# A change to a kernel

A Trainium2 kernel in Tile. Each change is traced through the code before it is run; then its result is given, and at the end why.

## The inputs

From the reference program:

~~~python
kernel_name = 'mk_gnn_preln_d2_gnn_r8_7d0ddf'
~~~

The reference program's inputs, by name, type and shape:

~~~text
x: float32 [1250, 1024]
src: int32 [41250]
dst: int32 [41250]
edge_type_2: int32 [41250]
L0_gnn_ln_weight: float32 [1024]
L0_gnn_W_rel: float32 [2, 1024, 286]
L0_gnn_W_root: float32 [1024, 286]
L0_gnn_conv_bias: float32 [286]
L0_gnn_wo_weight: float32 [286, 1024]
L1_gnn_W: float32 [1024, 1024]
L1_gnn_a: float32 [1, 2048]
~~~

## The kernel

This version passes the check below. Parts that the changes do not touch are left out, as marked.

~~~python
from contextlib import ExitStack
import concourse.bass as bass
import concourse.tile as tile
from concourse import mybir
from concourse.masks import make_identity
from concourse._compat import with_exitstack
F32 = mybir.dt.float32
F16 = mybir.dt.float16
BF16 = mybir.dt.bfloat16
I32 = mybir.dt.int32
U16 = mybir.dt.uint16
AF = mybir.ActivationFunctionType
ALU = mybir.AluOpType
AX = mybir.AxisListType
PSUM = bass.MemoryType.PSUM
def _bcast_rows(ap, n_part, width, offset=0):
    return bass.AP(tensor=ap.tensor, offset=ap.offset + offset, ap=[[0, n_part], [1, width]])
F32R = mybir.dt.float32r
# ... lines 19 to 29 stand in the diff
    nc = tc.nc
    ctx = out_ctx
    N, D = x.shape
    E = src.shape[0]
    F = w_root.shape[1]
    P = 125
    T = N // P
    NCH = E // P
    QP = 110
    J = NCH // QP
    U = 8
    KD = D // 128
    WY = 3 * F + 2
    HALF = 3 * F // 2
    SPLIT = [(0, 417), (417, 834), (834, 1250)]
    FB = [(0, 128), (128, 256), (256, F)]
    xs = [t_[:P] for t_ in xs_full]
    cnt = cnt_raw.bitcast(U16)[:P, :T * 2 * N].rearrange("p (t r n) -> p t r n", t=T, r=2)
    lnw = const.tile([128, KD], F32, name="lnw_g")
    bias = const.tile([P, F], F32, name="bias_g")
    wpool_ctx = ExitStack()
    wo_p = wpool_ctx.enter_context(tc.tile_pool(name="wo_p", bufs=1, side="right"))
    wcat = [w[:, :3 * F] for w in wt]
    wo_sb = wo_p.tile([128, 3, D], F32, name="wo_g")
    with ExitStack() as ec:
        ep = ec.enter_context(tc.tile_pool(name="ep", bufs=1))
        eraw = ep.tile([QP, 3, J * P], I32, name="eraw")
        for i, (a, eng) in enumerate(((dst, nc.sync), (src, nc.scalar), (etype, nc.gpsimd))):
            eng.dma_start(eraw[:, i, :], a.rearrange("(q e) -> q e", q=QP))
        lnw_row = ep.tile([KD, 128], F32, name="lnw_row")
        nc.scalar.dma_start(lnw_row, ln_w.rearrange("(k p) -> k p", p=128))
        nc.scalar.dma_start(bias, _bcast_rows(conv_bias, P, F))
        for t in range(T):
            nc.sync.dma_start(xs[t], x[t * P:(t + 1) * P, :])
        for i, w in enumerate((w_root, w_rel[0], w_rel[1])):
            for k in range(KD):
                nc.scalar.dma_start(wcat[k][:, i * F:(i + 1) * F], w[k * 128:(k + 1) * 128, :])
        for i, (f0, f1) in enumerate(FB):
            nc.gpsimd.dma_start(wo_sb[:f1 - f0, i, :], wo[f0:f1, :])
        dstf = ep.tile([QP, J, P], F32, name="dstf")
        nc.vector.tensor_copy(dstf, eraw[:, 0, :].rearrange("q (j e) -> q j e", j=J))
        ef = ep.tile([QP, 2, J, P], F32, name="ef")
        nc.vector.scalar_tensor_tensor(
            ef[:, 0], eraw[:, 2, :].rearrange("q (j e) -> q j e", j=J), float(N), dstf,
            op0=ALU.mult, op1=ALU.add,
        )
        nc.vector.tensor_copy(ef[:, 1], eraw[:, 1, :].rearrange("q (j e) -> q j e", j=J))
        meta = ep.tile([P, NCH + U, 2], F32, name="meta")
        nc.vector.memset(meta[:, NCH:, :], -4.0 * N)
        nodes = ep.tile([P, N], F16, name="nodes")
        nc.gpsimd.iota(nodes, pattern=[[1, N]], base=0, channel_multiplier=0,
                       allow_small_or_imprecise_dtypes=True)
        keys = ep.tile([P, T, 2, 128], F16, name="keys")
        nc.gpsimd.iota(keys, pattern=[[P, T], [N, 2], [1, 128]], base=-N, channel_multiplier=0,
                       allow_small_or_imprecise_dtypes=True)
        first_node = ep.tile([QP, T, J], F32, name="first_node")
        nc.gpsimd.iota(first_node, pattern=[[P, T], [0, J]], base=0, channel_multiplier=0,
                       allow_small_or_imprecise_dtypes=True)
        chunk_no = ep.tile([QP, J], F32, name="chunk_no")
        nc.gpsimd.iota(chunk_no, pattern=[[1, J]], base=1, channel_multiplier=J,
                       allow_small_or_imprecise_dtypes=True)
        chunk_back = ep.tile([QP, J], F32, name="chunk_back")
        nc.vector.tensor_scalar(chunk_back, chunk_no, -1.0, float(NCH + 1), op0=ALU.mult, op1=ALU.add)
        lo = ep.tile([QP, J], F32, name="lo")
        nc.vector.tensor_reduce(lo, dstf, AX.X, ALU.min)
        nc.vector.tensor_scalar_add(lo, lo, -float(P))
        hi = ep.tile([QP, J], F32, name="hi")
        nc.vector.tensor_reduce(hi, dstf, AX.X, ALU.max)
        hit = ep.tile([QP, T, J], F32, name="hit")
        nc.vector.tensor_tensor(hit, first_node, lo[:, None, :].to_broadcast([QP, T, J]), ALU.is_gt)
        hit2 = ep.tile([QP, T, J], F32, name="hit2")
        nc.vector.tensor_tensor(hit2, first_node, hi[:, None, :].to_broadcast([QP, T, J]), ALU.is_le)
        nc.vector.tensor_mul(hit, hit, hit2)
        ends = ep.tile([QP, 2, T, J], F32, name="ends")
        for i, c in enumerate((chunk_back, chunk_no)):
            nc.vector.tensor_mul(ends[:, i], hit, c[:, None, :].to_broadcast([QP, T, J]))
        ends_q = ep.tile([QP, 2 * T], F32, name="ends_q")
        nc.vector.tensor_reduce(ends_q, ends.rearrange("q i t j -> q (i t) j"), AX.X, ALU.max)
        bounds = ep.tile([1, 2, T], I32, name="bounds")
        with tc.tile_pool(name="eps", bufs=2, space=PSUM) as eps:
            for i in range(2):
                for j in range(J):
                    pt = eps.tile([128, 128], F32, name="pt")
                    nc.tensor.transpose(pt[:P, :QP], ef[:, i, j, :], ident[:QP, :QP])
                    nc.vector.tensor_scalar_add(
                        meta[:, j:NCH:J, i], pt[:P, :QP], -float(N) if i == 0 else 0.0
# ... lines 116 to 140 left out
        for t in range(T):
# ... lines 142 to 145 left out
            with tc.For_i(begin, end, U) as c:
                cur = cur_p.tile([P, U, 2], F32, name="cur")
                nc.vector.tensor_copy(cur, meta[:, bass.ds(c, U), :])
                for u in range(U):
                    hot_d = hot_p.tile([P, 2, 128], BF16, name="hot_d")
                    nc.vector.tensor_scalar(hot_d, keys[:, t], cur[:, u, 0:1], None, op0=ALU.is_equal)
                    hot_s = hot_p.tile([P, N], BF16, name="hot_s")
# ... lines 153 to 161 left out
    yh = ctx.enter_context(tc.tile_pool(name="yh", bufs=1))
# ... lines 163 to 234 left out
    with tc.tile_pool(name="work2", bufs=1) as work:
        def by_src(t, _):
            both = []
            for r in range(2):
                cf = work.tile([P, N], F32, name="cf", bufs=1)
# ... lines 240 to 286 left out
    n_al = const.tile([P, T], F32, name="n_al")
    n_ar = const.tile([P, T], F32, name="n_ar")
# ... lines 289 to 341 left out
            ex = work.tile([P, D], F32, name="ex")
            nc.vector.tensor_scalar_min(ex, hp, 0.0)
            nc.scalar.activation(ex, ex, AF.Exp)
            nc.vector.scalar_tensor_tensor(ex, ex, -1.0, xs[s], op0=ALU.add, op1=ALU.add)
            nc.vector.scalar_tensor_tensor(ex, hp, 0.0, ex, op0=ALU.max, op1=ALU.add)
            nc.sync.dma_start(out[s * P:(s + 1) * P, :], ex)
        in_stages(weights, sums)
def fast_arm(tc, ctx, edges, firsts, w_root, conv_bias, wo, w_gat, a_gat, out,
             ident, eps5, eps6, lnw, const, big, wt, wcat, bias, xs, cnt_raw,
             meta, keys, lows, hot_ck, ck, firsts_at, n_odd, iota_lo, iota_key, iota_ck, loads):
    nc = tc.nc
    D = w_gat.shape[0]
    F = w_root.shape[1]
    KD = D // 128
    HF = F // 2
    FB = [(0, 128), (128, 256)]
    YW = T * 64 + D // 2 + 1
    cnt = cnt_raw.rearrange("p (h r n) -> p h r n", h=T, r=2)
    cnt_w = cnt_raw.rearrange("p (c n) -> p c n", n=NPAD)
    yh = ctx.enter_context(tc.tile_pool(name="yh", bufs=1))
    ps = ctx.enter_context(tc.tile_pool(name="ps", bufs=2, space=PSUM))
    sm = ctx.enter_context(tc.tile_pool(name="sm", bufs=4))
    def small(name):
        return sm.tile([128, 1], F32, name=name)
    def bank(name, dtype=F32):
        return ps.tile([128, 4, 128], dtype, name=name, tag="tp", bufs=3)
    def own_bank(name):
        return ps.tile([128, 4, 128], F32, name=name, tag="own", bufs=1)
    def norm_relu(work, xt, n):
        st = sm.tile([128, 2, 6], F32, name="st")
        for i in range(2):
            nc.vector.bn_stats(st[:n, i, :], xt[:n, i * 512:(i + 1) * 512])
        mv = sm.tile([128, 2], F32, name="mv")
        nc.vector.bn_aggr(mv[:n], st[:n])
        rstd = small("rstd")
        nc.scalar.activation(rstd[:n], mv[:n, 1:2], AF.Sqrt, bias=eps5[:n], scale=1.0)
        nc.vector.reciprocal(rstd[:n], rstd[:n])
        nmr = small("nmr")
        nc.vector.scalar_tensor_tensor(nmr[:n], mv[:n, 0:1], -1.0, rstd[:n], op0=ALU.mult, op1=ALU.mult)
        h = work.tile([128, T * 128], F32, name="h")[:, :D]
        nc.scalar.activation(h[:n], xt[:n], AF.Relu, bias=nmr[:n], scale=rstd[:n])
        return h
    def transposed(work, h, n, turn):
        hT = work.tile([128, KD, 128], F32, name="hT", bufs=2)
        for g in range(KD // 4):
            pt = bank("tp")
            for i in range(4):
                k = 4 * g + i
                nc.tensor.transpose(pt[:, i, :n], h[:n, k * 128:(k + 1) * 128], ident[:n, :n])
            o = hT[:, 4 * g:4 * g + 4, :n]
            if (g + turn) % 2 == 0:
                nc.scalar.activation(o, pt[:, :, :n], AF.Copy)
            else:
                nc.vector.tensor_copy(o, pt[:, :, :n])
        return hT
    y0s, ybs = {}, {}
    with ExitStack() as c1:
        hot = c1.enter_context(tc.tile_pool(name="hot", bufs=5))
        room = [yh.tile([128, YW], F32, name=f"room{t}", tag=f"yh{t}") for t in (9, 8, 7)]
        rows = room[0][:, :3 * NG * J].bitcast(I32).rearrange("p (i q j) -> p i q j", i=3, j=J)
        raw = rows[:PE_]
        first = firsts_at[:PE_]
        idle = own_bank("idle")
        for _ in range(12):
            nc.tensor.matmul(idle[:, 0, :], ident, ident, start=True, stop=True)
        loads(0)
        nc.sync.dma_start(rows, edges)
        nc.sync.dma_start(firsts_at, _bcast_rows(firsts, 128, NG))
        loads(1)
        work = c1.enter_context(tc.tile_pool(name="work1", bufs=2))
        c1.enter_context(tc.manual_schedule(
            engines={mybir.EngineType.PE, mybir.EngineType.DVE, mybir.EngineType.Activation}))
        los = {}
        def low_hots(q):
            los[q // 2] = hot.tile([PE_, 128, 2 * J], BF16, name="lo", bufs=2)
            nc.vector.tensor_tensor(
                los[q // 2], iota_lo,
                lows[:, q:q + 2, :].rearrange("p q j -> p (q j)")[:, None, :].to_broadcast([PE_, 128, 2 * J]),
                ALU.is_equal,
            )
# ... lines 422 to 433 stand in the diff
                    last = los[(q - 1) // 2][:, :, ((q - 1) % 2) * J + J - 1]
                    carry = (a3[:, :, 0:1], last, hot_ck[:, q - 1, :, None])
                for j in range(J):
                    key = hot.tile([PE_, 2 * T * W], BF16, name="key")
                    nc.vector.tensor_scalar(key, iota_key, keys[:, q, j:j + 1], None, op0=ALU.is_equal)
                    nc.tensor.matmul(acc[:, :2 * T * W], los[q // 2][:, :, (q % 2) * J + j], key, start=(j == 0),
                                     stop=(j == J - 1))
                    if q and j == 0:
                        nc.tensor.matmul(*carry, start=False, stop=False)
                    if j == J - 1:
                        b = nc.values_load(first[0:1, q:q + 1], engines=[mybir.EngineType.Activation],
                                           min_val=0, max_val=N - 1)
                        nc.scalar.activation(cnt_w[:, :, bass.ds(b, W)], a3, AF.Copy)
                    yield
        chunk = chunks()
        def some(n):
            for _ in range(n):
                next(chunk, None)
        hs_, hTs, rmss, sts, mvs, rstds, pys, rests_ = {}, {}, {}, {}, {}, {}, {}, {}
        def statistics(t, i):
            n = ROWS[t]
            if i == 0:
                sts[t] = sm.tile([128, 2, 6], F32, name="st")
            nc.vector.bn_stats(sts[t][:n, i, :], xs[t][:n, i * 512:(i + 1) * 512])
            if i == 1:
                mvs[t] = mv = sm.tile([128, 2], F32, name="mv")
                nc.vector.bn_aggr(mv[:n], sts.pop(t)[:n])
                rstds[t] = rstd = small("rstd")
                nc.scalar.activation(rstd[:n], mv[:n, 1:2], AF.Sqrt, bias=eps5[:n], scale=1.0)
        def norm(t):
            n, mv, rstd = ROWS[t], mvs.pop(t), rstds.pop(t)
            nc.vector.reciprocal(rstd[:n], rstd[:n])
            nmr = small("nmr")
            nc.vector.scalar_tensor_tensor(nmr[:n], mv[:n, 0:1], -1.0, rstd[:n], op0=ALU.mult, op1=ALU.mult)
            hs_[t] = h = work.tile([128, D], F32, name="h")
            for i in range(1 if t else 2):
                c = slice(0, D) if t else slice(i * 512, i * 512 + 512)
                nc.scalar.activation(h[:n, c], xs[t][:n, c], AF.Relu, bias=nmr[:n], scale=rstd[:n])
        def square(t):
            n = ROWS[t]
            sq = work.tile([128, D], F32, name="sq", tag="rest", bufs=1)
            ssq = small("ssq")
            nc.scalar.activation(sq[:n], hs_[t][:n], AF.Square, accum_out=ssq[:n])
            rmss[t] = rms = small("rms")
            nc.scalar.activation(rms[:n], ssq[:n], AF.Sqrt, bias=eps6[:n], scale=1.0 / D)
        def turn(t, g):
            if g == 0:
                hTs[t] = work.tile([128, KD, 128], F32, name="hT", bufs=2), []
            n, pt = ROWS[t], bank("tp")
            hTs[t][1].append(pt)
            for i in range(4):
                k = 4 * g + i
                nc.tensor.transpose(pt[:, i, :n], hs_[t][:n, k * 128:(k + 1) * 128], ident[:n, :n])
        def scaled(t, g):
            n, (hT, pts) = ROWS[t], hTs[t]
            for i in range(4):
                k = 4 * g + i
                nc.scalar.activation(hT[:, k, :n], pts[g][:, i, :n], AF.Copy, scale=lnw[:, k:k + 1])
        def residual(t):
            n = ROWS[t]
            nc.gpsimd.dma_start(xs[t][:n], hs_.pop(t)[:n], accum_op=ALU.add)
        def first_part(t):
            n, py = ROWS[t], pys[t]
            nc.vector.reciprocal(rmss[t][:n], rmss[t][:n])
            rms = rmss[t]
            y = yh.tile([128, YW], F32, name=f"y{t}", tag=f"yh{t}")
            y0, yb = y[:, :F], y[:, F:].bitcast(BF16).rearrange("p (s r f) -> p s r f", s=3, r=2)
            y0s[t], ybs[t] = y0, yb
            nc.vector.scalar_tensor_tensor(
                y0[:n].rearrange("p (a b) -> p a b", a=2), py[:n, :, F:F + HF], rms[:n],
                bias[:n].rearrange("p (a b) -> p a b", a=2), op0=ALU.mult, op1=ALU.add,
            )
            nc.scalar.activation(yb[:n, 0, :, :F], py[:n, :, :F], AF.Copy, scale=rms[:n])
            nc.gpsimd.memset(yb[:n, 0, :, F:F + 1], 1.0)
        def second_part(t):
            n, py, yb, rms = ROWS[t], pys.pop(t), ybs[t], rmss.pop(t)
            rest = work.tile([128, D], F32, name="rest", tag="rest", bufs=1)[:, :2 * F].rearrange("p (r f) -> p r f", r=2)
            rests_[t] = rest
            nc.vector.scalar_tensor_tensor(rest[:n], py[:n, :, :F], rms[:n], yb[:n, 0, :, :F],
                                           op0=ALU.mult, op1=ALU.subtract)
            nc.scalar.activation(yb[:n, 1, :, :F], rest[:n], AF.Copy)
        def third_part(t):
            n, rest, yb = ROWS[t], rests_.pop(t), ybs[t]
# ... lines 517 to 523 stand in the diff
        norm(0)
        nc.vector.tensor_scalar(tile_of, raw[:, 0], 7, None, op0=ALU.logical_shift_right)
        nc.vector.scalar_tensor_tensor(block, tile_of, 2.0, raw[:, 1], op0=ALU.mult, op1=ALU.add)
        nc.vector.tensor_tensor(d, raw[:, 2], first[:, :, None].to_broadcast([PE_, NG, J]), ALU.subtract)
        nc.vector.scalar_tensor_tensor(keys, block, float(W), d, op0=ALU.mult, op1=ALU.add)
        for g in range(2):
            turn(0, g)
        for g in range(2):
            scaled(0, g)
        nc.vector.scalar_tensor_tensor(lows, tile_of, -128.0, raw[:, 0], op0=ALU.mult, op1=ALU.add)
        low_hots(0)
        def carried():
            nc.vector.tensor_tensor(step[:, :NG - 1], first[:, 1:], first[:, :NG - 1], ALU.subtract)
            nc.vector.tensor_scalar(step[:, NG - 1:], first[:, NG - 1:], -1.0, float(N), op0=ALU.mult, op1=ALU.add)
            for j in range(J):
                nc.gpsimd.tensor_scalar(limit[:, :, j], step, -1.0 if j < J - 1 else 0.0, W - 1.0,
                                        op0=ALU.add, op1=ALU.min)
# ... lines 541 to 547 stand in the diff
            nc.vector.scalar_tensor_tensor(over, d, -1.0, over, op0=ALU.mult, op1=ALU.max)
            nc.vector.scalar_tensor_tensor(over[:, :, 0], step, -float(W), over[:, :, 0], op0=ALU.add, op1=ALU.max)
            nc.vector.tensor_tensor(over[:, 0, 0:1], over[:, 0, 0:1], firstf[:, 0:1], ALU.max)
            nc.vector.memset(worst, 0.0)
            nc.vector.tensor_reduce(worst[:PE_], over, AX.XY, ALU.max)
        turned_worst = []
        def turn_worst():
            turned_worst.append(bank("tp"))
            nc.tensor.transpose(turned_worst[0][:1, 0, :], worst, ident)
        def worst_over():
            pt = turned_worst[0]
            nc.vector.tensor_reduce(worst[:1], pt[:1, 0, :], AX.X, ALU.max)
            nc.vector.tensor_scalar_max(n_odd, worst[:1], 0.0)
        def clear_if_odd():
            odd = nc.values_load(n_odd, engines=[mybir.EngineType.Activation], min_val=0, max_val=8192)
            with tc.If(odd > 0):
                nc.scalar.activation(cnt_raw, eps6.to_broadcast([128, 2 * T * NPAD]), AF.Copy, scale=0.0)
        plan = {
            6: lambda t: (residual(t), t + 2 < T and statistics(t + 2, 0)),
            8: lambda t: t + 1 < T and turn(t + 1, 0),
            9: lambda t: (t + 2 < T and statistics(t + 2, 1), t + 1 < T and scaled(t + 1, 0)),
            10: lambda t: t + 1 < T and turn(t + 1, 1),
            11: lambda t: t + 2 < T and norm(t + 2),
            12: lambda t: t + 1 < T and scaled(t + 1, 1),
            13: lambda t: t + 2 < T and square(t + 2),
        }
        first_plan = {
            6: lambda t: carried(),
            8: lambda t: statistics(1, 0),
            9: lambda t: statistics(1, 1),
            10: lambda t: norm(1),
            11: lambda t: square(0),
            12: lambda t: (residual(0), turn(1, 0)),
            13: lambda t: (scaled(1, 0), turn(1, 1)),
            14: lambda t: statistics(2, 0),
            15: lambda t: (statistics(2, 1), scaled(1, 1)),
        }
        late_plan = {(1, 1): lambda: square(1), (1, 2): lambda: norm(2), (1, 12): lambda: square(2),
                     (2, 1): lambda: count_over(), (2, 4): lambda: turn_worst(), (2, 6): lambda: worst_over(),
                     (2, 12): lambda: clear_if_odd()}
        done, late = 0, 5
        SK = 2 * KD
        for t in range(T):
            pys[t] = ps.tile([128, 2, 512], F32, name="mm")
            for i in range(SK):
                r, k = divmod(i, KD) if t else (i % 2, i // 2)
                if t:
                    if i == 3:
                        first_part(t - 1)
                    elif i == 7:
                        second_part(t - 1)
                    elif i == 10:
                        third_part(t - 1)
                for at, work_of in (first_plan if t == 0 else plan).items():
                    if i == at:
                        work_of(t)
                if (t, i) in late_plan:
                    late_plan[t, i]()
                nc.tensor.matmul(pys[t][:ROWS[t], r, :F + HF], hTs[t][0][:, k, :ROWS[t]], wcat[k][:, r, :],
                                 start=(k == 0), stop=(k == KD - 1))
                want = min(NG * J, -(-NG * J * max(t * SK + i + 1 - late, 0) // (T * SK - 6 - late)))
                some(want - done)
                done = max(done, want)
        for part in (first_part, second_part, third_part):
            part(T - 1)
    wg = wt
    H = D // 2
    w2 = [w.rearrange("p (h c) -> p h c", h=2) for w in wg]
    work = ctx.enter_context(tc.tile_pool(name="work2", bufs=1))
    dram = ctx.enter_context(tc.tile_pool(name="dram", bufs=1, space=bass.MemoryType.DRAM))
    xd = [dram.tile([128, D], F32, name=f"xd{t}") for t in range(T)]
    squares = [dram.tile([128, T * 128], F16, name=f"squares{t}") for t in range(T)]
    one = const.tile([128, 1], F32, name="one")
    nc.vector.memset(one, 1.0)
    def long_tile(name):
        return work.tile([128, T * 128], F32, name=name, tag="z", bufs=2)
    def turned(name):
        return work.tile([128, KD, 128], F32, name=name, tag="hT", bufs=2)
    wo_of = [long_tile("wo")[:, :D], long_tile("wo")[:, :D]]
    FR = F - 256
    rest_w = work.tile([128, T * 128], F32, name="rest_w", tag="h")[:, :D]
    nc.gpsimd.memset(rest_w, 0.0)
    rests = [meta[:, D + 128 * i:D + 128 * i + 128].rearrange("p (a b) -> p a b", a=4) for i in range(2)]
    nc.gpsimd.memset(meta[:, D:D + 256], 0.0)
    os2 = [meta[:, 288 * i:288 * i + F] for i in range(2)]
    a_of = [turned("a").rearrange("p k n -> p (k n)") for _ in range(2)]
    def load_weights(k):
        nc.sync.dma_start(w2[k][:, :, :H], w_gat[k * 128:(k + 1) * 128, :].rearrange("p (h c) -> p h c", h=2))
    for i in range(2):
        nc.sync.dma_start(a_of[i], _bcast_rows(a_gat, 128, D, offset=i * D))
    for k in range(2):
        load_weights(k)
    for (f0, f1), w in zip(FB, wo_of):
        nc.sync.dma_start(w, wo[f0:f1, :])
    for i in range(4):
        nc.sync.dma_start(rest_w[32 * i:32 * i + FR], wo[256:F, :])
    for k in range(2, KD):
        load_weights(k)
    spare = meta[:, D + 256:D + 256 + D]
    high_w = spare
    wo4 = work.tile([128, T * 128], F32R, name="wo4")[:, :D]
    def split_rest():
        nc.vector.tensor_scalar(high_w.bitcast(I32), rest_w.bitcast(I32), -4096, None, op0=ALU.bitwise_and)
        nc.vector.tensor_copy(wo4[:64], high_w[:64])
        nc.vector.tensor_tensor(wo4[64:], rest_w[64:], high_w[64:], ALU.subtract)
    def score_column(k, i):
        nc.vector.scalar_tensor_tensor(spare.rearrange("p (h c) -> p h c", h=2), w2[k][:, :, :H], -1.0,
                                       a_of[i].rearrange("p (h c) -> p h c", h=2), op0=ALU.mult,
                                       op1=ALU.mult, accum_out=w2[k][:, i, H:])
    def means(t):
        n = ROWS[t]
        pm = ps.tile([128, 2, 512], F32, name="mm")
        o = os2[t % 2]
        for r in range(2):
            for h in range(T):
                k = ROWS[h]
                for s in range(3):
                    f = F + 1 if s == 0 else F
                    nc.tensor.matmul(pm[:n, r, :f], cnt[:k, h, r, t * 128:t * 128 + n],
                                     ybs[h][:k, s, r, :f],
                                     start=(h == 0 and s == 0), stop=(h == T - 1 and s == 2))
        inv = sm.tile([128, 2], F32, name="inv2")
        nc.vector.tensor_scalar_max(inv[:n], pm[:n, :, F], 1.0)
        nc.vector.reciprocal(inv[:n], inv[:n])
# ... lines 672 to 689 left out
    def turn_back(t, o):
# ... lines 691 to 695 left out
        oT = meta[:, 576:832].rearrange("p (a b) -> p a b", a=2)
# ... lines 697 to 716 left out
    score = const.tile([128, 2, T], F32, name="score")
    nc.vector.memset(score, 0.0)
    n_al, n_ar = score[:, 0, :], score[:, 1, :]
    tenths = const.tile([128, T], F32, name="tenths")
    nc.vector.memset(tenths, 0.0)
    rows = meta[:, D + 2:D + 2 + T * 128].rearrange("p (t n) -> p t n", t=T)
# ... lines 723 to 760 left out
    def new_places():
# ... lines 762 to 765 left out
        slots.extend([meta[:, :H + 1], meta[:, H + 1:D + 2]])
# ... lines 767 to 815 left out
    def seventh(o, a, b, j, start):
        c0, c1 = JS[j]
        for k in range(KH):
            nc.tensor.matmul(o[:a.shape[2], :c1 - c0], a[:, k, :], b[k][:, c0:c1], start=(start and k == 0),
# ... lines 820 to 873 left out
    def place(ap, t0=0):
        v = ap.rearrange("p (t n) -> p t n", n=128)
        return t0, t0 + v.shape[1], v
# ... lines 877 to 1033 left out
    for (i, j), after in zip(order, order[1:] + [None]):
# ... lines 1035 to 1068 left out
    ends = [slots[i][:, :HD] for i in range(5, 9)] + [meta[:, i * HD:i * HD + HD] for i in range(2)]
# ... lines 1070 to 1124 left out
        multiply(0, 0, "m")
        inverse(0)
        elu_of(0, 0)
        multiply(0, 1, "m")
        lesser(2)
        times_counts(2)
        high_parts(2)
        low_parts(2)
        elu_of(0, 1)
        put_out(0, 0)
        load_rest(1, 0)
        sum_rows(1)
        multiply(1, 0, "m")
        inverse(1)
        differences(2)
        multiply(1, 1, "m")
        for s in range(2, T):
            more = s + 1 < T
            open_block(s, 0)
            multiply(s, 0, "hl")
            if s > 2:
                scale(s - 1, 1)
            sum_weights(s)
            if more:
                exps(s + 1)
            put_out(s - 2, 1)
            load_rest(s - 1, 1)
            if more:
                for a, b in ((0, 4), (4, 8), (8, T)):
                    lesser(s + 1, a, b)
                    times_counts(s + 1, a, b)
            elu_of(s - 1, 0)
            put_out(s - 1, 0)
            load_rest(s, 0)
            if more:
                scale(s, 0)
                high_parts(s + 1)
                low_parts(s + 1)
            else:
                load_rest(s, 1)
                scale(s, 0)
            if s > 2:
                multiply(s - 1, 1, "m")
            open_block(s, 1)
            multiply(s, 1, "hl")
            sum_rows(s)
            multiply(s, 0, "m")
            if more:
                differences(s + 1)
            inverse(s)
            elu_of(s - 1, 1)
        scale(T - 1, 1)
        elu_of(T - 1, 0)
        multiply(T - 1, 1, "m")
        put_out(T - 2, 1)
        put_out(T - 1, 0)
        elu_of(T - 1, 1)
        put_out(T - 1, 1)
@with_exitstack
def gnn_kernel(
    ctx: ExitStack,
    tc: tile.TileContext,
    x: bass.AP,
    src: bass.AP,
    dst: bass.AP,
    etype: bass.AP,
    ln_w: bass.AP,
    w_rel: bass.AP,
    w_root: bass.AP,
    conv_bias: bass.AP,
    wo: bass.AP,
    w_gat: bass.AP,
    a_gat: bass.AP,
    edges: bass.AP,
    firsts: bass.AP,
    w_cat: bass.AP,
    lnw_cols: bass.AP,
    out: bass.AP,
):
    nc = tc.nc
# ... lines 1205 to 1211 stand in the diff
        return ([big.tile([128, D + 2], F32, name=f"x{t}", tag=f"x{t}")[:, :D] for t in range(T)],
                big.tile([128, 2 * T * NPAD], F16, name="cnt", tag="cnt"),
                [big.tile([128, D + 2], F32, name=f"w{k}", tag=f"w{k}") for k in range(KD)])
    xs, cnt_raw, wt = large_tiles()
    wcat = [w[:, :3 * F].rearrange("p (r f) -> p r f", r=2) for w in wt]
    def load_x(t):
        nc.sync.dma_start(xs[t][:ROWS[t]], x[t * 128:t * 128 + ROWS[t], :])
    def loads(part):
        if part == 0:
            for c in (slice(0, 512), slice(512, D)):
                nc.sync.dma_start(xs[0][:, c], x[:128, c])
        for k in range(1) if part == 0 else range(1, KD):
            nc.sync.dma_start(wt[k][:, :3 * F], w_cat[k * 128:(k + 1) * 128, :])
            if k == 3:
                load_x(1)
        if part == 0:
            return
        nc.sync.dma_start(bias, _bcast_rows(conv_bias, 128, F))
        for t in range(2, T):
            load_x(t)
    eps5 = const.tile([128, 1], F32, name="eps5")
    nc.vector.memset(eps5, 1e-5)
    eps6 = const.tile([128, 1], F32, name="eps6")
    nc.vector.memset(eps6, 1e-6)
    ones = const.tile([128, 1], F32, name="ones")
    lnw = const.tile([128, KD], F32, name="lnw")
    nc.scalar.dma_start(lnw, lnw_cols)
    nc.scalar.activation(ones, eps5, AF.Sqrt)
    bias = const.tile([128, F], F32, name="bias")
# ... lines 1241 to 1249 stand in the diff
    lows = parts[1].bitcast(F16).rearrange("p (q j) -> p q j", j=J)
    hot_ck = parts[2].bitcast(BF16).rearrange("p (q c) -> p q c", c=2 * T)
    iota_lo = parts[3].bitcast(F16).rearrange("p (l j) -> p l j", j=2 * J)
    nc.vector.memset(ones, 1.0)
    iota_key, iota_ck, ck = parts[4].bitcast(F16), parts[5].bitcast(F16), parts[6]
    firsts_at = meta[:, at - NG:at].bitcast(I32)
    nc.gpsimd.iota(iota_key, pattern=[[1, 2 * T * W]], base=0, channel_multiplier=0,
                   allow_small_or_imprecise_dtypes=True)
    nc.gpsimd.iota(iota_lo, pattern=[[1, 128], [0, 2 * J]], base=0, channel_multiplier=0,
                   allow_small_or_imprecise_dtypes=True)
    nc.gpsimd.iota(iota_ck, pattern=[[1, 2 * T]], base=1, channel_multiplier=0,
                   allow_small_or_imprecise_dtypes=True)
    nc.gpsimd.memset(cnt_raw.rearrange("p (c n) -> p c n", n=NPAD)[:, :, N:], 0.0)
    with ExitStack() as arm:
        fast_arm(tc, arm, edges, firsts, w_root, conv_bias, wo, w_gat, a_gat, out, ident, eps5, eps6, lnw, const,
                 big, wt, wcat, bias, xs, cnt_raw, meta, keys, lows, hot_ck, ck, firsts_at, n_odd, iota_lo, iota_key, iota_ck,
                 loads)
    odd = nc.values_load(n_odd, min_val=0, max_val=8192)
    with tc.If(odd > 0):
        with ExitStack() as arm:
            xs, cnt_raw, wt = large_tiles()
            general_arm(tc, arm, x, src, dst, etype, ln_w, w_rel, w_root, conv_bias, wo, w_gat, a_gat, out,
                        ident, ones, eps5, eps6, const, [w[:, :D] for w in wt], xs, cnt_raw)
_INS = ['x', 'src', 'dst', 'edge_type_2', 'L0_gnn_ln_weight', 'L0_gnn_W_rel', 'L0_gnn_W_root',
        'L0_gnn_conv_bias', 'L0_gnn_wo_weight', 'L1_gnn_W', 'L1_gnn_a']
# ... lines 1275 to 1281 stand in the diff
        'edges': _np.pad(lists.reshape(3, NG, J, PE_).transpose(3, 0, 1, 2), ((0, 128 - PE_), (0, 0), (0, 0), (0, 0))),
        'firsts': inputs['dst'][::GE],
        'w_cat': _np.concatenate([rel[0], root[:, :half], rel[1], root[:, half:]], axis=1),
        'lnw_cols': inputs['L0_gnn_ln_weight'].reshape(-1, 128).T,
    }
def kernel(**inputs):
    import numpy as _np
    import concourse.bacc as _bacc
    import concourse.tile as _tile
    from concourse import mybir as _mybir
    from concourse.bass_utils import run_bass_kernel_spmd as _run
    nc = _bacc.Bacc("TRN2", target_bir_lowering=False, num_devices=1,
                      dynamic_dma_scratch_size=8192)
    inputs = {name: _np.asarray(inputs[name]) for name in _INS}
    inputs.update(_laid_out(inputs))
    arrays, args = {}, []
    for name in inputs:
        a = _np.ascontiguousarray(inputs[name])
        arrays[f"in_{name}_dram"] = a
        args.append(nc.dram_tensor(f"in_{name}_dram", a.shape, _mybir.dt.from_np(a.dtype), kind="ExternalInput").ap())
    for i, (shape, dtype) in enumerate(_OUTS):
        dt = _mybir.dt.from_np(_np.dtype(dtype))
        args.append(nc.dram_tensor(f"out_{i}_dram", shape, dt, kind="ExternalOutput").ap())
    with _tile.TileContext(nc) as tc:
        gnn_kernel(tc, *args)
    r = _run(nc, [arrays], core_ids=[0])
    got = tuple(r.results[0][f"out_{i}_dram"] for i in range(len(_OUTS)))
    return got[0]
~~~

## The check

Each version is built for the chip and then run in the instruction-level simulator with its race detector on. The run must end, and the outputs must be finite and agree with the reference within bounds. A version can fail by a data race, a semaphore race, a deadlock, NaN or inf, wrong values, a read of memory that it has not written, or a refusal by the build. The simulator fills memory that was never written with NaN and refuses most reads of bytes that still belong to an earlier tile. Tile gives a tile its slot at its first write; tiles of one tag take their slots in the order in which the code first writes them, while other ready work may be reordered; a deadlock over slots is found when the kernel is built.

## Change 1, to the kernel above

~~~diff
--- before.py
+++ after.py
@@ -19,11 +19,11 @@
 N = 1250
 T = 10
 ROWS = [min(128, N - t * 128) for t in range(T)]
-PE_ = 125
-J = 3
+PE_ = 128
+J = 2
 GE = J * PE_
-NG = 110
-W = 16
+NG = 162
+W = 12
 NPAD = 1280
 def general_arm(tc, out_ctx, x, src, dst, etype, ln_w, w_rel, w_root, conv_bias, wo, w_gat, a_gat, out,
                 ident, ones, eps5, eps6, const, wt, xs_full, cnt_raw):
@@ -422,12 +422,13 @@
         def carry_hots(q, q1):
             nc.vector.tensor_tensor(hot_ck[:, q:q1], iota_ck[:, None, :].to_broadcast([PE_, q1 - q, 2 * T]),
                                     ck[:, q:q1, None].to_broadcast([PE_, q1 - q, 2 * T]), ALU.is_equal)
+        CARRIES = {15: 60, 60: 111, 111: NG}
         def chunks():
             for q in range(NG):
                 if q % 2 == 0 and q // 2 not in los:
                     low_hots(q)
-                if q in (10, 40, 75):
-                    carry_hots(q, {10: 40, 40: 75, 75: NG}[q])
+                if q in CARRIES:
+                    carry_hots(q, CARRIES[q])
                 acc = (own_bank if q % 4 == 3 else bank)("acc").rearrange("p a b -> p (a b)")
                 a3 = acc[:, :2 * T * W].rearrange("p (c w) -> p c w", w=W)
                 if q:
@@ -517,7 +518,7 @@
             nc.vector.tensor_tensor(yb[:n, 2, :, :F], rest[:n], yb[:n, 1, :, :F], ALU.subtract)
         tile_of = room[1][:PE_, :NG * J].bitcast(I32).rearrange("p (q j) -> p q j", j=J)
         block, d = (room[1][:PE_, i * NG * J:(i + 1) * NG * J].rearrange("p (q j) -> p q j", j=J) for i in (1, 2))
-        step, firstf, limit, over = (room[2][:PE_, a * NG:b * NG] for a, b in ((1, 2), (2, 3), (3, 6), (6, 9)))
+        step, firstf, limit, over = (room[2][:PE_, a * NG:b * NG] for a, b in ((1, 2), (2, 3), (3, 3 + J), (3 + J, 3 + 2 * J)))
         limit, over = (v.rearrange("p (q j) -> p q j", j=J) for v in (limit, over))
         for i in range(2):
             statistics(0, i)
@@ -541,7 +542,7 @@
             nc.gpsimd.tensor_copy(firstf, first)
             nc.vector.tensor_tensor(ck, d[:, :, J - 1], step, ALU.is_equal)
             nc.vector.scalar_tensor_tensor(ck, block[:, :, J - 1], 1.0, ck, op0=ALU.add, op1=ALU.mult)
-            carry_hots(0, 10)
+            carry_hots(0, 15)
         worst = small("worst")
         def count_over():
             nc.vector.tensor_tensor(over, d, limit, ALU.subtract)
@@ -1205,7 +1206,7 @@
     D = x.shape[1]
     F = w_root.shape[1]
     KD = D // 128
-    assert x.shape[0] == N and NG * GE == src.shape[0] and F % 2 == 0
+    assert x.shape[0] == N and 0 <= NG * GE - src.shape[0] < GE and F % 2 == 0
     const = ctx.enter_context(tc.tile_pool(name="const", bufs=1))
     big = ctx.enter_context(tc.tile_pool(name="big", bufs=1))
     def large_tiles():
@@ -1241,9 +1242,9 @@
     ident = const.tile([128, 128], F32, name="ident")
     make_identity(nc, ident)
     n_odd = const.tile([1, 1], I32, name="n_odd")
-    meta = const.tile([128, 2376], F32, name="meta")
+    meta = const.tile([128, 2816], F32, name="meta")
     parts, at = [], 0
-    for size in (NG * J, NG * J // 2, NG * T, 3 * 128, T * W, T, NG, NG):
+    for size in (NG * J, NG * J // 2, NG * T, J * 128, T * W, T, NG, NG):
         parts.append(meta[:PE_, at:at + size])
         at += size
     keys = parts[0].rearrange("p (q j) -> p q j", j=J)
@@ -1275,7 +1276,9 @@
 _OUTS = [((1250, 1024), 'float32')]
 def _laid_out(inputs):
     import numpy as _np
-    lists = _np.stack([inputs['src'], inputs['edge_type_2'], inputs['dst']])
+    behind = (0, NG * GE - inputs['src'].shape[0])
+    lists = _np.stack([_np.pad(inputs['src'], behind, constant_values=32767), _np.pad(inputs['edge_type_2'], behind),
+                       _np.pad(inputs['dst'], behind, mode='edge')])
     rel, root = inputs['L0_gnn_W_rel'], inputs['L0_gnn_W_root']
     half = root.shape[1] // 2
     return {
~~~

### Trace

1. The diff, hunk by hunk.
- Constants: `PE_` 125→128, `J` 3→2, so `GE` 375→256; `NG` 110→162, `W` 16→12.
- `CARRIES` replaces the `(10, 40, 75)` breakpoints with 15, 60, 111. It touches `hot_ck`, `ck`, `iota_ck`.
- The `room[2]` slices `limit` and `over` become functions of `J`.
- `carried()` now calls `carry_hots(0, 15)`.
- The assertion admits a partly filled last group.
- `meta` grows from 2376 to 2816 words; the `iota_lo` part becomes `J * 128`.
- `_laid_out` pads the edge lists at the end.

2. Sizes. The old assertion gives 110·375 = 41250 edges. Now 162·256 = 41472, a difference of 222, which is at least 0 and below 256. `inputs['dst'][::GE]` gives ceil(41250/256) = 162 entries, equal to `NG`. The reshape to (3, 162, 2, 128) and its transpose give 128 partitions of 972 words, and the partition pad is 0. This closes.

3. Padding values. Source 32767 gives tile 255 and low part 32767 − 32640 = 127. The block is 510, so the key is 510·12 + d = 6120 + d. `iota_key` runs 0..239, so no key matches and the padded edges add zero. In the last group the padded `dst` equals the last real one, so d is at most step − 1 and the limits min(step − 1, 11) and min(step, 11) are not exceeded on account of padding. This closes.

4. The `meta` parts: 324 + 162 + 1620 + 256 + 120 + 10 + 162 + 162 = 2816 words, exactly the tile. `lows` has 162·2 = 324 fp16, equal to 162·2. `iota_lo` has 512 fp16, equal to 128·4. `hot_ck` has 3240 bf16, equal to 162·20. `firsts_at` ends at 2816. No part overlaps another.

5. The rooms. `YW` is 640 + 512 + 1 = 1153 words with D = 1024. `rows` needs 972, the three arrays in `room[1]` need 972, and `over` ends at 7·162 = 1134. All fit. `bass.ds(b, W)` reaches at most 1249 + 12 = 1261, below 1280. `acc` uses 240 of 512 fp32, inside one 2 KiB bank.

6. SBUF. `meta` adds 1760 bytes per partition. In the hot pool `lo` shrinks by 2·512 and `key` by 5·160 bytes, 1824 in all, so the first phase does not grow. Later phases do grow by 1760 bytes. Their pools are partly in left-out lines, so that total cannot be formed.

7. Group windows. The average degree is 33, so 256 edges cover about 8 nodes against a window of 12. Should `dst` be less even, `worst_over()` raises `n_odd` from what `count_over()` finds, and the other arm handles it. The carry covers only chunk `J - 1`, and `limit` uses `J - 1` as well, so J = 2 is handled consistently.

8. Does every carry read a written part of `hot_ck`? Group q reads `hot_ck[:, q - 1, :, None]` in `carry`, and the matmul is issued by `if q and j == 0: nc.tensor.matmul(*carry, start=False, stop=False)`. The writers are `carry_hots(0, 15)` in `carried()`, then `carry_hots` at q = 15, 60 and 111. For q = 15, group 14 is in the first range, and the range 15..59 is written in that same trip. At q = 60 and 111 the previous group's entry was written by the previous range, and the last range ends at 162. These later boundaries close. The first range depends on when `carried()` runs.

9. Timing of the first chunks. `first_plan` places `carried()` at i = 6 of t = 0. With `late = 5`, `T * SK - 6 - late` is 160 − 11 = 149.
- t = 0, i = 4: max(0, 0) gives want = 0.
- t = 0, i = 5: want = ceil(324·1/149) = ceil(2.174) = 3, so `some(3)` runs.
- t = 0, i = 6: `carried()` is issued before this trip's `some`.

Under the old constants ceil(330/149) is also 3, and three chunks were exactly group 0 with J = 3, so group 1 began after `carried()`.

10. The three `next` calls at i = 5 with J = 2. The first yields after q = 0, j = 0. The second issues q = 0, j = 1 with its ACT copy into `cnt_w`, then yields. The third enters q = 1: `low_hots` is not needed, 1 is not in `CARRIES`, `acc` is allocated and `carry` is built from `los[0]` and `hot_ck[:, 0, :, None]`. At j = 0 the key matmul is issued, then the carry matmul, and only then comes the yield. So the carry matmul of group 1 precedes `carried()` in the program.

11. Could another line have filled `hot_ck[:, 0]` first? It is `parts[2]`, words 486..2105 of `meta`. The printed writes to `meta` before this point are the iotas into parts 3, 4 and 5, `firsts_at` at words 2654..2815, and `keys` and `lows` in parts 0 and 1. None touches part 2; its only writer in this phase is `carry_hots`. Could scheduling move the write ahead? PE, DVE and Activation are under `manual_schedule`, and a read met before its writer takes no dependency on that later writer. The later DVE write has instead to wait for this read. The read therefore precedes the write.

12. Consequence. The moving operand of group 1's carry is memory that was never written, NaN-filled in the simulator. If it passed, the NaN would accumulate into column 0 of `acc`, go through the ACT copy into `cnt_w`, and from there into the means. The read comes first.

13. Weighing. The layout, padding and window changes close on the arithmetic above; later space stays open with modest growth. The read in step 10 happens on every schedule, early in the run: J = 2 makes three chunks reach into group 1 one trip before `carried()`. The forecast is a failure by reading never-written `hot_ck`, with NaN as its downstream face.

Verdict before the run: it reads memory that it has not written, or goes out of bounds (chance of passing: 4 in 100).

### Result

The version read memory that it had not written, or went out of bounds.

~~~text
RuntimeError: Attempt to read data for sbuf tensor meta_95 (id: 32) accessed memory that's uninitialized
~~~

## Trying a fix

Step 10 of the trace found this fault. The tensor `meta` in the message holds `hot_ck`, and the first carry reads entry 0 at i = 5, while `carried()` is issued at i = 6. A repair must issue that write first. Moving its `first_plan` entry leaves the chunk rate alone.

~~~diff
--- before.py
+++ after.py
@@ -574,5 +574,5 @@
         }
         first_plan = {
-            6: lambda t: carried(),
+            5: lambda t: carried(),
             8: lambda t: statistics(1, 0),
             9: lambda t: statistics(1, 1),
~~~

The plan entry of a trip runs before its `some`, so `carry_hots(0, 15)` now precedes the carry of group 1, and later ranges are already written in time. The inputs of `carried()`, namely `first`, `d` and `block`, are issued before the loop. No tile size, slot order or chunk count changes, and the failing version already built. The remaining risk is a value or race fault that the uninitialized read hid. Chance of passing: 88 in 100.

The patched version passed the check.

The run confirms that issuing `carried()` at i = 5 closes the uninitialized read; the patched version was not run on a chip. The patch cures the fault and keeps the change whole. It gives up issuing the first batch's three key compares, two of group 0 and one of group 1, ahead of the carry setup, though in that batch only group 1's carry needs that setup. A call of `carried()` just before the `for t` loop would also serve. Besides the three inputs listed in the forecast, `carried()` reads `iota_ck`, which is also written earlier.

## Why change 1 failed

The carry matmul of a group reads selectors of the group before it, so `carry_hots` must be issued for that entry first. The rule comes from `hot_ck[:, q - 1, :, None]` in `chunks()`. Before the change, `J = 3` protected it: the first batch of three chunks ended exactly with group 0. A chip would be harmed too (not run): the matmul would take leftover SBUF bytes as carry selectors.

The trace in hindsight. Steps 9 to 11 decided it, and their counts hold.

Step 12 is false in "column 0 of `acc`": the carry writes `a3[:, :, 0:1]`, which is column 0 of each of 20 blocks, that is columns 0, 12, up to 228. This does not affect the cause.

Step 6 left space open because of left-out lines. The patched version keeps the same sizes, so its build settles that. Its pass is also consistent, for the checked inputs, with the padding and windows of steps 3 to 7, though it does not show which arm produced the output.

To carry over. When a change alters how many chunks make up a group, or how many chunks a pacing formula issues at a time, recount which group each batch reaches and whether the setup call that writes its operands is issued before it.
